# A change to a kernel

A Trainium2 kernel in raw Bass. Each change is traced through the code before it is run; then its result is given, and at the end why.

## The inputs

From the reference program:

~~~python
kernel_name = 'mk_conv_attn_hybrid_d2_conv_nchw128_r2_78ef41'
_drawn_inputs = setup_inputs
def setup_inputs(seed: int=0):
    np.random.seed(seed)
    _w = jnp.asarray
    def _rec_inputs():
        import jax
        import jax.numpy as jnp
        _gk = jax.random.key(seed)
        x = -0.0005207 + 1.001 * jax.random.normal(jax.random.fold_in(_gk, 1), (4, 64, 32, 32), jnp.float32)
        return x
    x = _rec_inputs()
    def _L0_conv_setup():
        import jax, jax.numpy as jnp
        import numpy as np
        B, C, H, W = (4, 64, 32, 32)
        MEDIA_C = 32
        key = jax.random.key(seed)
        ks = jax.random.split(key, 5)
        return {'x': jax.random.normal(ks[0], (B, C, H, W), dtype=jnp.float32), 'wq': jax.random.normal(ks[1], (MEDIA_C, C), dtype=jnp.float32) * (1.0 / np.sqrt(C)), 'wk': jax.random.normal(ks[2], (MEDIA_C, C), dtype=jnp.float32) * (1.0 / np.sqrt(C)), 'wv': jax.random.normal(ks[3], (MEDIA_C, C), dtype=jnp.float32) * (1.0 / np.sqrt(C)), 'wo': jax.random.normal(ks[4], (C, MEDIA_C), dtype=jnp.float32) * (1.0 / np.sqrt(MEDIA_C))}
    _L0_conv_all = _L0_conv_setup()
    _L0_conv_in = {k: v for k, v in _L0_conv_all.items() if k in ('wq', 'wk', 'wv', 'wo')}
    del _L0_conv_all
    def _L1_attn_setup():
        import jax, jax.numpy as jnp
        import numpy as np
        key = jax.random.key(seed)
        inputs = jax.random.normal(key, (4, 2048, 64), dtype=jnp.float32)
        return {'inputs': inputs}
    _L1_attn_all = _L1_attn_setup()
    _L1_attn_in = {k: v for k, v in _L1_attn_all.items() if k in ()}
    del _L1_attn_all
    def _L1_ffn_setup():
        import jax, jax.numpy as jnp
        import numpy as np
        B, N, D, C, E, K = (8, 4096, 64, 64, 8, 2)
        key = jax.random.key(seed)
        k0, k1, k2 = jax.random.split(key, 3)
        x = jax.random.normal(k0, (B, N, D), dtype=jnp.float32)
        router_w = jax.random.normal(k1, (D, E), dtype=jnp.float32) * 0.05
        router_b = jnp.zeros((E,), dtype=jnp.float32)
        expert_w = jax.random.normal(k2, (E, D, C), dtype=jnp.float32) * (1.0 / np.sqrt(D))
        expert_b = jnp.zeros((E, C), dtype=jnp.float32)
        return {'x': x, 'router_w': router_w, 'router_b': router_b, 'expert_w': expert_w, 'expert_b': expert_b}
    _L1_ffn_all = _L1_ffn_setup()
    _L1_ffn_in = {k: v for k, v in _L1_ffn_all.items() if k in ('router_w', 'router_b', 'expert_w', 'expert_b')}
    del _L1_ffn_all
    return {'x': x, 'L0_conv_wq': _L0_conv_in['wq'], 'L0_conv_wk': _L0_conv_in['wk'], 'L0_conv_wv': _L0_conv_in['wv'], 'L0_conv_wo': _L0_conv_in['wo'], 'L1_ffn_router_w': _L1_ffn_in['router_w'], 'L1_ffn_router_b': _L1_ffn_in['router_b'], 'L1_ffn_expert_w': _L1_ffn_in['expert_w'], 'L1_ffn_expert_b': _L1_ffn_in['expert_b']}
def setup_inputs(seed=0):
    import zlib
    import numpy as np
    out = dict(_drawn_inputs(seed))
    spreads = {'L1_ffn_router_b': (0.0, 0.1), 'L1_ffn_expert_b': (0.0, 0.274)}
    factors = {}
    for name, (base, spread) in spreads.items():
        noise = np.random.default_rng([zlib.crc32(name.encode()), seed]).standard_normal(out[name].shape)
        drawn = base * np.exp(spread * noise) if base else spread * noise
        out[name] = jnp.asarray(drawn.astype(out[name].dtype))
    for name, factor in factors.items():
        out[name] = (out[name] * factor).astype(out[name].dtype)
    return out
~~~

## The kernel

This version passes the check below. Parts that the changes do not touch are left out, as marked.

~~~python
from contextlib import ExitStack
import concourse.bass as bass
from concourse import mybir
ALU = mybir.AluOpType
ACT = mybir.ActivationFunctionType
AX = mybir.AxisListType
F32 = mybir.dt.float32
F32R = mybir.dt.float32r
F16 = mybir.dt.float16
P = 128
B, C, N, M, E = 4, 64, 1024, 32, 8
CHUNK = 512
T = N // P
EPS = 1e-5
ONE = M
ROW = 3 * M
ROOT_C = float(C) ** 0.5
SHIFT = float(C) / 2
RING = 3
ON_POOL = [0, 2]
ON_VECTOR = 3
SUM_ORDER = [1, 0, 3, 2]
MX_AT = [[], [0, 1], [2, 3], [4], [5], [6], [7], []]
FIRST = (["w3", "q", "k", "vx"] + [f"mx{i}" for i in range(T)] + ["mrow"] + [f"st{j}" for j in range(T)]
         + ["q+", "k+", "po", "vx+"])
BODY = []
LAST = []
for j in range(T):
    BODY += [f"s{j}"] + [f"mx{i}" for i in MX_AT[j]] + {5: ["yT-"], 7: ["mrow"]}.get(j, [])
    LAST += [f"s{j}"] + ["yT-"] * (j == 5)
for j in range(T):
    BODY += [f"st{j}"] + {5: ["wT"], 7: ["rt"]}.get(j, [])
BODY = [(name, n % RING) for n, name in enumerate(BODY)]
BODY += [("q+", 1), ("k+", 2), ("po", 0), ("e0", 1), ("e1", 0), ("vx+", 2), ("e3", 2), ("e2", 1)]
LAST += ["wT", "rt", "e0", "e1", "e2", "e3"]
LAST = [(name, n % RING) for n, name in enumerate(LAST)]
FIRST = [(name, n % RING) for n, name in enumerate(FIRST)]
def chunk(h):
    return slice(h * CHUNK, (h + 1) * CHUNK)
def use(uses, name):
    return [n for n, _ in uses].index(name)
def last_use(uses, buf):
    return ([n for n, b in uses if b == buf] or [None])[-1]
def col(tile):
    return (tile % 2) * CHUNK + (tile // 2) * P
def build(nc, x, wq, wk, wv, wo, rw, rb, ew, eb, out):
    ctx = ExitStack()
    with ctx:
        def sb(name, shape, dt=F32):
            return ctx.enter_context(nc.sbuf_tensor(name, shape, dt))
        def sem(name):
            return ctx.enter_context(nc.semaphore(name))
        ident = sb("ident", [P, P])
        ident_h = sb("ident_h", [P, P], F16)
        ident_r = sb("ident_r", [P, P], F32R)
        filler = sb("filler", [P, CHUNK], F16)
        minus_half = sb("minus_half", [P, T])
        shift = sb("shift", [P, 1])
        ramp = sb("ramp", [P, T, E])
        w3 = sb("w3", [ROW, 2, C])
        wo4 = sb("wo4", [C, 4, M])
        w1 = sb("w1", [P, 2, 3, M], F32R)
        w2 = sb("w2", [P, 2, 3, M], F32R)
        vx1 = sb("vx1", [P, M + C], F32R)
        vx2 = sb("vx2", [P, M + C], F32R)
        wo_blk = sb("wo_blk", [P, 2, C + 1])
        e_in = sb("e_in", [P, E, C])
        e1 = sb("e1", [P, E * C], F32R)
        e2 = sb("e2", [P, E * C], F32R)
        r_in = sb("r_in", [P, E])
        r12 = sb("r12", [P, 2, E], F32R)
        rb_all = sb("rb_all", [P, E])
        eb_in = sb("eb_in", [T * E, C])
        eb_blk = sb("eb_blk", [T * E, T, C])
        tile_mask = sb("tile_mask", [T * E, T])
        xin = sb("xin", [P, B + 1, N])
        xst = sb("xst", [P, N], F32R)
        qst = sb("qst", [P, N], F32R)
        kst = sb("kst", [P, N], F32R)
        qk_f = sb("qk_f", [P, N])
        val = sb("val", [P, T, C])
        xt = sb("xt", [P, T, C])
        rowmax = sb("rowmax", [P, T])
        nmax = sb("nmax", [P, T, ROW + 2], F32R)
        nmax_f = sb("nmax_f", [P, T])
        prob1 = sb("prob1", [P, 2, N])
        prob2 = sb("prob2", [P, 2, N])
        agg = sb("agg", [P, CHUNK])
        rinv1 = sb("rinv1", [P, T])
        tok1 = sb("tok1", [P, T, C])
        tdiv = sb("tdiv", [P, T, C])
        stats1 = sb("stats1", [P, T, 6])
        sm1 = sb("sm1", [P, 7, T])
        cen1 = sb("cen1", [P, T, C])
        u = sb("u", [P, T, C])
        uhl = sb("uhl", [P, T, 3, C], F16)
        zst = sb("zst", [P, N], F16)
        zsw = sb("zsw", [P, N], F16)
        rsum2 = sb("rsum2", [P, T])
        rinv2 = sb("rinv2", [P, T])
        att2 = sb("att2", [P, CHUNK])
        tok2 = sb("tok2", [P, T, C])
        odiv = sb("odiv", [P, T, C])
        stats2 = sb("stats2", [P, T, 6])
        sm2 = sb("sm2", [P, 7, T])
        cen2 = sb("cen2", [P, T, C])
        wdup = sb("wdup", [P, T, 2, C])
        wst = sb("wst", [P, N], F32R)
        lg_1 = sb("lg_1", [P, T, E])
        lg = sb("lg", [P, T, E])
        top8 = sb("top8", [P, T, E])
        cand = sb("cand", [P, 2, T, E])
        cand2 = sb("cand2", [P, T, E])
        landing = sb("landing", [P, 1])
        pick1 = sb("pick1", [P, T, E])
        pick2 = sb("pick2", [P, T, E])
        gm = sb("gm", [P, 7, T])
        gate = sb("gate", [P, 2 * T, E])
        gate_t = sb("gate_t", [T * E, P])
        prod = sb("prod", [P, T // 2, E, 2, C])
        half = sb("half", [P, E // 2, 2, C])
        quart = sb("quart", [P, E // 4, 2, C])
        ysum = sb("ysum", [P, T, C])
        ybias = sb("ybias", [P, T, C])
        yres = sb("yres", [P, T, C])
        y = sb("y", [P, T, C])
        ob = sb("ob", [P, CHUNK])
        ring = ctx.enter_context(nc.psum_tensor("ring", [P, RING, 2, CHUNK], F32))
        acc1 = ctx.enter_context(nc.psum_tensor("acc1", [P, CHUNK], F32))
        acc2 = ctx.enter_context(nc.psum_tensor("acc2", [P, CHUNK], F32))
        s_fill = sem("ring_filled")
        s_const = sem("const_ready")
        s_filler = sem("filler_ready")
        s_pool = sem("pool_step")
        s_shift = sem("shift_ready")
        s_w3 = sem("w3_loaded")
        s_wol = sem("wo_loaded")
# ... lines 138 to 177 left out
        s_oT = sem("att2_read")
        s_t2 = sem("rinv2_ready")
        s_tk2 = sem("tok2_ready")
# ... lines 181 to 200 left out
        s_tree = sem("tree_step")
        s_tail = sem("last_experts_summed")
        s_tail_v = sem("last_experts_summed_v")
        s_yT = sem("last_y_turned")
        s_y = sem("y_ready")
        s_ob = sem("out_ready")
        s_out = sem("out_stored")
        s_ob_free = sem("ob_free")
        RELEASE = {"w3": (s_wts, 3, 3), "q": (s_qks, 2, 2), "k": (s_qks, 2, 4), "vx": (s_vx, 2, 2),
                   "q+": (s_qf, 1, 1), "k+": (s_kf, 1, 1), "vx+": (s_vx, 2, 4),
                   "mrow": (s_mrow, 2, 2), "po": (s_po, 1, 1),
                   "wT": (s_ws, 2, 2), "rt": (s_lg, 1, 1), "yT-": (s_ob, 1, 2)}
        RELEASE.update({f"mx{i}": (s_mx, T, i + 1) for i in range(T)})
        RELEASE.update({f"st{j}": (s_p1, T, j + 1) for j in range(T)})
        RELEASE.update({f"s{j}": (s_p2, T, j + 1) for j in range(T)})
        RELEASE.update({f"e{g}": (s_prod, T // 2, T // 2 + g + 1) for g in range(T // 2)})
        NEXT = {"q+", "k+", "vx+", "mrow", "po"} | {f"mx{i}" for i in range(T)} | {f"st{j}" for j in range(T)}
        def release(name, part, i):
            s, per, at = RELEASE[name]
            image = i + (part == "body" and name in NEXT) - (name == "yT-")
            return s, image * per + at
        def place(part, name, i):
            uses = {"first": FIRST, "body": BODY, "last": LAST}[part]
            idx = use(uses, name)
            k = uses[idx][1]
            before = last_use(uses[:idx], k)
            if part == "first":
                return k, idx, (before, "first", 0) if before else None
            if part == "body":
                before = (before, "body", i) if before else (last_use(BODY, k), "body", i - 1)
                return k, len(FIRST) + i * len(BODY) + idx, before
            before = (before, "last", B - 1) if before else (last_use(BODY, k), "body", B - 2)
            return k, len(FIRST) + (B - 1) * len(BODY) + idx, before
        class Steps:
            def __init__(self, engine, s, per_image, b):
                self.engine, self.s, self.per, self.base, self.n = engine, s, per_image, b * per_image, 0
            def then(self, instruction):
                self.n += 1
                instruction.then_inc(self.s, 1)
                self.engine.wait_ge(self.s, self.base + self.n)
            def end(self):
                assert self.n == self.per, (self.n, self.per)
# ... lines 243 to 245 left out
            def load_x(b):
                for h in range(2):
                    sp.dma_start(xin[h * C:(h + 1) * C, b, :], x[b].rearrange("c h w -> c (h w)")).then_inc(s_x[b], 16)
# ... lines 249 to 263 left out
            def store(b, image):
                sp.wait_ge(s_ob, b + 2)
                for h in range(2):
                    sp.dma_start(image[:, h * CHUNK:(h + 1) * CHUNK], ob[h * C:(h + 1) * C, :]).then_inc(s_out, 16)
                sp.wait_ge(s_out, 2 * 16 * (b + 1))
                sp.sem_inc(s_ob_free, 1)
# ... lines 270 to 280 left out
        def _(pool):
# ... lines 282 to 290 left out
            pool.memset(minus_half[:, :], -0.5).then_inc(s_half, T // 2)
            pool.memset(y[:, :, :], 0.0).then_inc(s_y, 1)
            pool.memset(gate[:, T:2 * T, :], 0.0).then_inc(s_gbs, 1)
            pool.memset(xin[:, B, :], 0.0).then_inc(s_prod, T // 2)
            for e in range(E):
                last = pool.memset(ramp[:, :, e:e + 1], float(E - e))
            pool.memset(tile_mask[:, :], 1.0).then_inc(s_pool, 1)
            pool.wait_ge(s_pool, 2)
# ... lines 299 to 303 left out
            def rstd(b, s_ve, s_rs, sm):
                pool.wait_ge(s_ve, b + 1)
                pool.tensor_tensor(sm[:, 3, :], sm[:, 2, :], minus_half[:, :], ALU.pow).then_inc(s_rs, 1)
            def split_x(b, slot):
                pool.wait_ge(s_xr, b + 2)
                first = xst[C:P, :]
                pool.tensor_tensor(first, slot, first.bitcast(F32), ALU.subtract).then_inc(s_xs, 1)
                pool.wait_ge(s_xs, b + 2)
            def split_q(b):
                pool.wait_ge(s_qf, b)
                first = qst[M:2 * M, :]
                pool.tensor_tensor(first, qk_f[M:2 * M, :], first.bitcast(F32), ALU.subtract).then_inc(s_qks, 1)
                pool.wait_ge(s_qks, 2 * b + 3)
            def split_k(b):
                pool.wait_ge(s_kf, b)
                first = kst[2 * M:3 * M, :]
                pool.tensor_tensor(first, qk_f[2 * M:3 * M, :], first.bitcast(F32), ALU.subtract).then_inc(s_qks, 1)
                pool.wait_ge(s_qks, 2 * b + 4)
            def sum_pair(b, g, tree):
                pool.wait_ge(s_prod, (T // 2) * (b + 1) + g + 1)
                p = prod[:, g]
                pool.tensor_tensor(half[:, :, :, :], p[:, 0:E // 2], p[:, E // 2:E], ALU.add).then_inc(s_half, 1)
                pool.wait_ge(s_half, (T // 2) * (b + 1) + g + 1)
                tree.then(pool.tensor_tensor(quart[:, :, :, :], half[:, 0:E // 4], half[:, E // 4:E // 2], ALU.add))
                tree.then(pool.tensor_tensor(ysum[:, 2 * g:2 * g + 2, :], quart[:, 0], quart[:, 1], ALU.add))
            def residual(b, tree):
                tree.then(pool.tensor_tensor(yres[:, :, :], ysum[:, :, :], tok2[:, :, :], ALU.add))
                pool.wait_ge(s_gbs, b + 2)
                pool.tensor_tensor(y[:, :, :], yres[:, :, :], ybias[:, :, :], ALU.add).then_inc(s_y, 1)
            pool.wait_ge(s_const, 5)
            split_x(1, xin[C:P, 1, :])
# ... lines 335 to 338 left out
            with pool.Fori(0, B - 1) as i:
                pool.wait_ge(s_y, i + 1)
                split_x(i + 2, xin[C:P, bass.ds(i + 2, 1), :].rearrange("p a n -> p (a n)"))
                rstd(i, s_ve2, s_rs2, sm2)
# ... lines 343 to 363 left out
        def _(pe):
            def take(part, name, i):
                k, _, before = place(part, name, i)
                if before:
                    pe.wait_ge(*release(*before))
                return ring[:, k]
            def flat(buf):
                return buf.rearrange("p a n -> p (a n)")
# ... lines 372 to 384 left out
            def project_v(part, i, name):
                buf = take(part, name, i)
                for tile in range(T):
                    toks = xst[:, col(tile):col(tile) + P]
                    o = (tile % 4) * (M + C)
                    pe.matmul(buf[:, tile // 4, o:o + M + C], toks, vx1[:, :], start=True, stop=False)
                    mm = pe.matmul(buf[:, tile // 4, o:o + M + C], toks, vx2[:, :], start=False, stop=True)
                mm.then_inc(s_fill, 1)
            def max_scores(part, i, b, tile):
                buf = take(part, f"mx{tile}", i)
                if tile == 0:
                    pe.wait_ge(s_qks, 2 * (b + 2))
                for h in range(2):
                    mm = pe.matmul(buf[:, h, :], kst[0:ROW, col(tile):col(tile) + P], qst[0:ROW, h * CHUNK:(h + 1) * CHUNK],
                                   start=True, stop=True)
                mm.then_inc(s_fill, 1)
            def max_row(part, i, b):
                buf = take(part, "mrow", i)
                pe.wait_ge(s_nm, 2 * (b + 1))
                for tile in range(T):
                    c = col(tile)
                    mm = pe.matmul(flat(buf)[0:ROW + 2, c:c + P], nmax[:, tile, :], ident_r[:, :], start=True, stop=True)
                mm.then_inc(s_fill, 1)
            def scores1(part, i, b, j):
                buf = take(part, f"st{j}", i)
                if j == 0:
                    pe.wait_ge(s_mrow, 2 * (b + 1))
                for h in range(2):
                    mm = pe.matmul(buf[:, h, :], qst[0:ROW + 2, col(j):col(j) + P], kst[0:ROW + 2, h * CHUNK:(h + 1) * CHUNK],
                                   start=True, stop=True)
                mm.then_inc(s_fill, 1)
            def weigh(acc, stationary, prob, j, s_p, s_sum, b):
                pe.wait_ge(s_p, T * b + j + 1)
                for h in range(2):
                    mm = pe.matmul(acc[h * C:(h + 1) * C, :], stationary[:, j, :], prob[:, j % 2, h * CHUNK:(h + 1) * CHUNK],
                                   start=(j == 0), stop=(j == T - 1))
                if j == T - 1:
                    mm.then_inc(s_sum, 1)
            def project_out(part, i, b):
                buf = take(part, "po", i)
                pe.wait_ge(s_agg, b + 1)
                for t in range(4):
                    o = (t % 2) * 2 * (C + 1)
                    mm = pe.matmul(buf[:, t // 2, o:o + 2 * (C + 1)], agg[:, t * P:(t + 1) * P],
                                   wo_blk[:, :, :].rearrange("p h c -> p (h c)"), start=True, stop=True)
                mm.then_inc(s_fill, 1)
            def u_transposed(b):
                pe.wait_ge(s_gbs, b + 1)
                pe.wait_ge(s_uh, b + 1)
                pe.wait_ge(s_u, b + 1)
                for which, bank in ((1, acc2), (0, acc1)):
                    for tile in range(T):
                        c = col(tile)
                        mm = pe.transpose(bank[:, :].bitcast(F16)[:, c:c + P],
                                          uhl[:, tile, which:which + 2, :].rearrange("p a c -> p (a c)"), ident_h[:, :])
                    mm.then_inc(s_uT, 1)
            def scores2(part, i, b, j):
                buf = take(part, f"s{j}", i)
                if j == 0:
                    pe.wait_ge(s_z, 2 * (b + 1))
                z = zst[:, col(j):col(j) + P]
                for h in range(2):
                    pe.matmul(buf[:, h, :], z, zst[:, h * CHUNK:(h + 1) * CHUNK], start=True, stop=False)
                    mm = pe.matmul(buf[:, h, :], z, zsw[:, h * CHUNK:(h + 1) * CHUNK], start=False, stop=True)
                mm.then_inc(s_fill, 1)
            y_flat = y[:, :, :].rearrange("p t c -> p (t c)")
            def back_transposed(part, i, name, src, s_src, value):
                buf = take(part, name, i)
                pe.wait_ge(s_src, value)
                for t in range(4):
                    mm = pe.transpose(buf[:, 0, t * P:(t + 1) * P], src[:, t * P:(t + 1) * P], ident[:, :])
                mm.then_inc(s_fill, 1)
            def att2_transposed(b):
                pe.wait_ge(s_att2, b + 1)
                for t in range(4):
                    mm = pe.transpose(acc2[:, t * P:(t + 1) * P], att2[:, t * P:(t + 1) * P], ident[:, :])
                mm.then_inc(s_o, 1)
            def w_transposed(part, i, b):
                buf = take(part, "wT", i)
                for h in range(2):
                    pe.wait_ge(s_w, 2 * b + h + 1)
                    for tile in range(h, T, 2):
                        c = col(tile)
                        mm = pe.transpose(flat(buf)[:, c:c + P], wdup[:, tile].rearrange("p a c -> p (a c)"), ident[:, :])
                    mm.then_inc(s_fill if h else s_wT, 1)
            def route(part, i, b):
                buf = take(part, "rt", i)
                pe.wait_ge(s_ws, 2 * (b + 1))
                for tile in range(T):
                    toks = wst[:, col(tile):col(tile) + P]
                    mm = pe.matmul(buf[:, 0, tile * 2 * E:(tile + 1) * 2 * E], toks, r12[:, :, :].rearrange("p a e -> p (a e)"),
                                   start=True, stop=True)
                mm.then_inc(s_fill, 1)
            def experts(part, i, b, g):
                buf = take(part, f"e{g}", i)
                for h in range(2):
                    toks = wst[:, col(2 * g + h):col(2 * g + h) + P]
                    pe.matmul(buf[:, h, :], toks, e1[:, :], start=True, stop=False)
                    mm = pe.matmul(buf[:, h, :], toks, e2[:, :], start=False, stop=True)
                mm.then_inc(s_fill, 1)
            def gates_transposed(b):
                pe.wait_ge(s_oT, b + 1)
                pe.wait_ge(s_gate, b + 1)
                pe.transpose(acc2[:, 0:P], gate[:, :, :].rearrange("p t e -> p (t e)"), ident[:, :]).then_inc(s_gT, 1)
            def expert_bias(b):
                pe.wait_ge(s_gt, b + 1)
                pe.matmul(acc2[:, :], gate_t[:, :], eb_blk[:, :, :].rearrange("p t c -> p (t c)"),
                          start=True, stop=True).then_inc(s_gb, 1)
            def keep_clock(n):
                for _ in range(n):
                    pe.matmul(acc1[:, :], filler[:, 0:P], filler[:, :], start=True, stop=True)
            pe.wait_ge(s_filler, 1)
            keep_clock(9)
            buf = take("first", "w3", 0)
            pe.wait_ge(s_const, 2)
            pe.wait_ge(s_w3, 3 * 16)
            pe.transpose(buf[:, 0, 0:ROW], w3[:, :, :].rearrange("p a c -> p (a c)"), ident[0:ROW, 0:ROW]).then_inc(s_fill, 1)
            keep_clock(2)
            pe.wait_ge(s_wts, 3)
            project_qk("first", 0, 0, 0, "q")
            project_qk("first", 0, 0, 1, "k")
            project_v("first", 0, "vx")
            for tile in range(T):
                max_scores("first", 0, 0, tile)
                if tile >= RING - 1:
                    keep_clock(2)
            pe.wait_ge(s_wol, 2 * 16)
            pe.transpose(acc2[:, 0:C], wo4[:, :, :].rearrange("p a m -> p (a m)"), ident[0:C, 0:C]).then_inc(s_woT, 1)
            keep_clock(7)
            max_row("first", 0, 0)
            keep_clock(3)
            for j in range(T):
                scores1("first", 0, 0, j)
                if j:
                    weigh(acc1, val, prob1, j - 1, s_p1, s_av1, 0)
            project_qk("first", 0, 1, 0, "q+")
            weigh(acc1, val, prob1, T - 1, s_p1, s_av1, 0)
            project_qk("first", 0, 1, 1, "k+")
            pe.wait_ge(s_wblk, 2)
            project_out("first", 0, 0)
            project_v("first", 0, "vx+")
            pe.wait_ge(s_es, 3)
            keep_clock(26)
            u_transposed(0)
            for k in range(RING):
                pe.wait_ge(*release(last_use(FIRST, k), "first", 0))
            with pe.Fori(0, B - 1) as i:
                for j in range(T):
                    scores2("body", i, i, j)
                    for tile in MX_AT[j]:
                        max_scores("body", i, i + 1, tile)
                    if j == 7:
                        max_row("body", i, i + 1)
                    if j:
                        weigh(acc2, u, prob2, j - 1, s_p2, s_av2, i)
                    if j == 5:
                        back_transposed("body", i, "yT-", y_flat, s_y, i + 1)
                weigh(acc2, u, prob2, T - 1, s_p2, s_av2, i)
                scores1("body", i, i + 1, 0)
                for j in range(1, T):
                    scores1("body", i, i + 1, j)
                    if j == 1:
                        att2_transposed(i)
                    if j == 7:
                        route("body", i, i)
                    weigh(acc1, val, prob1, j - 1, s_p1, s_av1, i + 1)
                    if j == 5:
                        w_transposed("body", i, i)
                project_qk("body", i, i + 2, 0, "q+")
                weigh(acc1, val, prob1, T - 1, s_p1, s_av1, i + 1)
                project_qk("body", i, i + 2, 1, "k+")
                project_out("body", i, i + 1)
                gates_transposed(i)
                experts("body", i, i, 0)
                experts("body", i, i, 1)
                expert_bias(i)
                project_v("body", i, "vx+")
                keep_clock(4)
                experts("body", i, i, 3)
                keep_clock(4)
                u_transposed(i + 1)
                experts("body", i, i, 2)
            b = B - 1
            for j in range(T):
                scores2("last", b, b, j)
                if j:
                    weigh(acc2, u, prob2, j - 1, s_p2, s_av2, b)
                if j == 5:
                    back_transposed("last", b, "yT-", y_flat, s_y, b + 1)
            weigh(acc2, u, prob2, T - 1, s_p2, s_av2, b)
            att2_transposed(b)
            keep_clock(28)
            w_transposed("last", b, b)
            keep_clock(4)
            route("last", b, b)
            experts("last", b, b, 0)
            experts("last", b, b, 1)
            experts("last", b, b, 2)
            gates_transposed(b)
            experts("last", b, b, 3)
            pe.wait_ge(s_tk2, B)
            pe.wait_ge(s_gt, B)
            for t in SUM_ORDER:
                part_sum = (acc1, acc2)[t // 2][:, t % 2 * P:(t % 2 + 1) * P]
                pe.matmul(part_sum, tok2[:, 2 * t:2 * t + 2, :].rearrange("p h c -> p (h c)"), ident[:, :], start=True, stop=False)
                pe.matmul(part_sum, eb_blk[:, 2 * t:2 * t + 2, :].rearrange("p h c -> p (h c)"), gate_t[:, :],
                          start=False, stop=False)
                if t in ON_POOL or t == ON_VECTOR:
                    if t in ON_POOL:
                        pe.wait_ge(s_tail, ON_POOL.index(t) + 1)
                    else:
                        pe.wait_ge(s_tail_v, 1)
                    mm = pe.matmul(part_sum, ysum[:, 2 * t:2 * t + 2, :].rearrange("p h c -> p (h c)"), ident[:, :],
                                   start=False, stop=True)
                else:
                    pe.wait_ge(s_prod, (T // 2) * B + t + 1)
                    for e in range(E):
                        mm = pe.matmul(part_sum, prod[:, t, e].rearrange("p h c -> p (h c)"), ident[:, :],
                                       start=False, stop=(e == E - 1))
                mm.then_inc(s_yT, 1)
        @block.scalar
        def _(act):
            def filled(part, name, i):
                k, n, _ = place(part, name, i)
                act.wait_ge(s_fill, n + 1)
                return ring[:, k]
            def flat(buf):
                return buf.rearrange("p a n -> p (a n)")
            def round_x(slot):
                act.activation(xst[:, :], slot, ACT.Copy).then_inc(s_xr, 1)
            def round_qk(part, i, name, dst):
                act.activation(dst[0:ROW, :], flat(filled(part, name, i))[0:ROW, :], ACT.Copy)
            def keep_whole(part, i, name, rows, s):
                buf = filled(part, name, i)
                act.activation(qk_f[rows, :], flat(buf)[rows, :], ACT.Copy).then_inc(s, 1)
            def values(part, i, b, name):
                buf = filled(part, name, i)
                b4 = buf[:, :, 0:4 * (M + C)].rearrange("p a (t c) -> p a t c", c=M + C)
                act.activation(val[:, :, 0:M].rearrange("p (a t) c -> p a t c", a=2), b4[:, :, :, 0:M],
                               ACT.Copy).then_inc(s_vx, 1)
                act.wait_ge(s_tk1, b)
                act.activation(xt[:, :, :].rearrange("p (a t) c -> p a t c", a=2), b4[:, :, :, M:M + C],
                               ACT.Copy).then_inc(s_vx, 1)
            def max_row(part, i):
                buf = filled(part, "mrow", i)
                act.activation(kst[ROW:ROW + 2, 0:CHUNK], buf[ROW:ROW + 2, 0, :], ACT.Copy).then_inc(s_mrow, 1)
            def exp1(part, i, j):
                act.activation(prob1[:, j % 2, :], flat(filled(part, f"st{j}", i)), ACT.Exp).then_inc(s_p1, 1)
            def exp2(part, i, j):
                act.activation(prob2[:, j % 2, :], flat(filled(part, f"s{j}", i)), ACT.Exp, bias=shift[:, :],
                               accum_out=rsum2[:, j:j + 1]).then_inc(s_p2, 1)
            def copy_sums(dst, src, s_sum, b, s_ready):
                act.wait_ge(s_sum, b + 1)
                act.activation(dst, src, ACT.Copy).then_inc(s_ready, 1)
            def copy_high(b):
                act.wait_ge(s_un, b + 1)
                act.activation(uhl[:, :, 2, :], u[:, :, :], ACT.Copy).then_inc(s_uh, 1)
            def stack_swapped(b):
                act.wait_ge(s_uT, 2 * b + 1)
                act.activation(zsw[:, :], acc2[:, :].bitcast(F16), ACT.Copy).then_inc(s_z, 1)
            def round_w(part, i, b):
                k, used, _ = place(part, "wT", i)
                for h in range(2):
                    if h:
                        act.wait_ge(s_fill, used + 1)
                    else:
                        act.wait_ge(s_wT, b + 1)
                    act.activation(wst[:, h * CHUNK:(h + 1) * CHUNK], ring[:, k, h, :], ACT.Copy).then_inc(s_wr, 1)
            def gap_exp(b):
                act.wait_ge(s_gap, b + 1)
                act.activation(gm[:, 3, :], gm[:, 2, :], ACT.Exp).then_inc(s_eg, 1)
            def copy_gates(b):
                act.wait_ge(s_gT, b + 1)
                act.activation(gate_t[:, :], acc2[0:T * E, 0:P], ACT.Copy).then_inc(s_gt, 1)
            def result(part, name, i, image):
                buf = filled(part, name, i)
                act.wait_ge(s_ob_free, image + 1)
                act.activation(ob[:, :], buf[:, 0, :], ACT.Copy).then_inc(s_ob, 1)
            act.wait_ge(s_x[0], 32)
            for h in range(2):
                act.activation(xst[:, chunk(h)], xin[:, 0, chunk(h)], ACT.Copy).then_inc(s_xr, 1)
            buf = filled("first", "w3", 0)
            for r in range(3):
                act.activation(w1[:, :, r, :], buf[:, 0, 0:2 * M].rearrange("p (a m) -> p a m", a=2), ACT.Copy).then_inc(s_wr1, 1)
            act.activation(vx1[:, 0:M], buf[:, 0, 2 * M:3 * M], ACT.Copy).then_inc(s_wr1, 1)
            for name, dst, s_rounded in (("q", qst, s_qr), ("k", kst, s_kr)):
                k, used, _ = place("first", name, 0)
                for h in range(2):
                    if h == 0:
                        act.wait_ge(s_qk0, 1 if name == "q" else 2)
                    else:
                        act.wait_ge(s_fill, used + 1)
                    act.activation(dst[0:ROW, chunk(h)], ring[0:ROW, k, h, :], ACT.Copy).then_inc(s_rounded, 1)
            values("first", 0, 0, "vx")
            act.wait_ge(s_x[1], 32)
            round_x(xin[:, 1, :])
            act.wait_ge(s_ew, (5 + T) * 16)
            act.activation(e1[:, :], e_in[:, :, :].rearrange("p e c -> p (e c)"), ACT.Copy).then_inc(s_er, 1)
            act.activation(r12[:, 0, :], r_in[:, :], ACT.Copy).then_inc(s_er, 1)
            max_row("first", 0)
            for j in range(T):
                exp1("first", 0, j)
            round_qk("first", 0, "q+", qst)
            copy_sums(agg[:, :], acc1[:, :], s_av1, 0, s_agg)
            keep_whole("first", 0, "q+", slice(M, 2 * M), s_qf)
            round_qk("first", 0, "k+", kst)
            keep_whole("first", 0, "k+", slice(2 * M, 3 * M), s_kf)
            values("first", 0, 1, "vx+")
            copy_high(0)
            stack_swapped(0)
            for b in range(2, B):
                act.wait_ge(s_x[b], 32)
            with act.Fori(0, B - 1) as i:
                for j in range(T - 1):
                    exp2("body", i, j)
                    if j == 4:
                        round_x(xin[:, bass.ds(i + 2, 1), :].rearrange("p a n -> p (a n)"))
                result("body", "yT-", i, i)
                exp2("body", i, T - 1)
                max_row("body", i)
                copy_sums(att2[:, :], acc2[:, :], s_av2, i, s_att2)
                for j in range(T):
                    exp1("body", i, j)
                    if j == 5:
                        round_w("body", i, i)
                gap_exp(i)
                round_qk("body", i, "q+", qst)
                copy_sums(agg[:, :], acc1[:, :], s_av1, i + 1, s_agg)
                keep_whole("body", i, "q+", slice(M, 2 * M), s_qf)
                round_qk("body", i, "k+", kst)
                copy_gates(i)
                keep_whole("body", i, "k+", slice(2 * M, 3 * M), s_kf)
                values("body", i, i + 2, "vx+")
                copy_sums(ybias[:, :, :].rearrange("p t c -> p (t c)"), acc2[:, :], s_gb, i, s_gbs)
                copy_high(i + 1)
                stack_swapped(i + 1)
            b = B - 1
            for j in range(T):
                exp2("last", b, j)
                if j == 6:
                    result("last", "yT-", b, b)
            copy_sums(att2[:, :], acc2[:, :], s_av2, b, s_att2)
            round_w("last", b, b)
            gap_exp(b)
            copy_gates(b)
            act.wait_ge(s_ob_free, B + 1)
            for half_sum in range(2):
                act.wait_ge(s_yT, 2 * (half_sum + 1))
                cols = slice(half_sum * CHUNK // 2, (half_sum + 1) * CHUNK // 2)
                act.activation(ob[:, cols], (acc1, acc2)[half_sum][:, 0:CHUNK // 2], ACT.Copy).then_inc(s_ob, 1)
        @block.vector
        def _(dve):
            def filled(part, name, i):
                k, n, _ = place(part, name, i)
                dve.wait_ge(s_fill, n + 1)
                return ring[:, k]
            def flat(buf):
                return buf.rearrange("p a n -> p (a n)")
            def wide(a, n):
                return a.unsqueeze(2).to_broadcast([P, T, n])
            def row_max(part, i, tile):
                dve.tensor_reduce(rowmax[:, tile:tile + 1], flat(filled(part, f"mx{tile}", i)), AX.X, ALU.max).then_inc(s_mx, 1)
            def negate_max(b):
                dve.wait_ge(s_mx, T * (b + 1))
                hi = nmax[:, :, ROW:ROW + 1]
                rm = rowmax[:, :].unsqueeze(2)
                dve.tensor_scalar(hi, rm, -1.0, None, ALU.mult).then_inc(s_nm, 1)
                dve.wait_ge(s_nm, 2 * b + 1)
                dve.scalar_tensor_tensor(out=nmax[:, :, ROW + 1:ROW + 2], in0=rm, scalar=-1.0, in1=hi.bitcast(F32),
                                         op0=ALU.mult, op1=ALU.subtract).then_inc(s_nm, 1)
            def max_row(part, i):
                buf = filled(part, "mrow", i)
                dve.tensor_copy(kst[ROW:ROW + 2, CHUNK:N], buf[ROW:ROW + 2, 1, :]).then_inc(s_mrow, 1)
            def tokens1(part, i, b):
                buf = filled(part, "po", i)
                po = buf[:, :, 0:4 * (C + 1)].rearrange("p a (t c) -> p a t c", c=C + 1)
                r4 = rinv1[:, :].rearrange("p (a t) -> p a t", a=2).unsqueeze(3)
                dve.reciprocal(r4, po[:, :, :, C:C + 1]).then_inc(s_t1, 1)
                dve.wait_ge(s_t1, b + 1)
                dve.tensor_tensor(tdiv[:, :, :].rearrange("p (a t) c -> p a t c", a=2), po[:, :, :, 0:C],
                                  r4.to_broadcast([P, 2, 4, C]), ALU.mult).then_inc(s_po, 1)
                dve.wait_ge(s_po, b + 1)
                dve.wait_ge(s_vx, 2 * b + 2)
                dve.tensor_tensor(tok1[:, :, :], tdiv[:, :, :], xt[:, :, :], ALU.add).then_inc(s_tk1, 1)
            def norm_stats(tok, s_tok, stats, sm, cen, s_ln, s_ve, s_cen, b):
                dve.wait_ge(s_tok, b + 1)
                ln = Steps(dve, s_ln, 3, b)
                for tile in range(T):
                    last = dve.bn_stats(stats[:, tile, :], tok[:, tile, :])
                ln.then(last)
                mean_e, var_e, mean_o, var_o = (stats[:, :, k] for k in (1, 2, 4, 5))
                dve.tensor_tensor(sm[:, 0, :], mean_e, mean_o, ALU.subtract)
                dve.scalar_tensor_tensor(out=sm[:, 4, :], in0=var_e, scalar=C * EPS, in1=var_o, op0=ALU.add, op1=ALU.add)
                ln.then(dve.tensor_tensor(sm[:, 1, :], mean_e, mean_o, ALU.add))
                dve.scalar_tensor_tensor(out=sm[:, 5, :], in0=sm[:, 0, :], scalar=C / 4.0, in1=sm[:, 0, :],
                                         op0=ALU.mult, op1=ALU.mult)
                ln.then(dve.tensor_scalar(sm[:, 6, :], sm[:, 1, :], -ROOT_C / 2, None, ALU.mult))
                ln.end()
                dve.tensor_tensor(sm[:, 2, :], sm[:, 4, :], sm[:, 5, :], ALU.add).then_inc(s_ve, 1)
                dve.scalar_tensor_tensor(out=cen[:, :, :], in0=tok[:, :, :], scalar=ROOT_C, in1=wide(sm[:, 6, :], C),
                                         op0=ALU.mult, op1=ALU.add).then_inc(s_cen, 1)
            def normalize1(b):
                dve.wait_ge(s_cen1, b + 1)
                dve.wait_ge(s_rs1, b + 1)
                dve.tensor_tensor(u[:, :, :], cen1[:, :, :], wide(sm1[:, 3, :], C), ALU.mult).then_inc(s_un, 1)
                dve.wait_ge(s_un, b + 1)
                dve.tensor_copy(uhl[:, :, 0, :], u[:, :, :]).then_inc(s_uh1, 1)
                dve.wait_ge(s_uh1, b + 1)
                dve.tensor_tensor(uhl[:, :, 1, :], u[:, :, :], uhl[:, :, 0, :], ALU.subtract).then_inc(s_u, 1)
            def stack_u(b):
                dve.wait_ge(s_uT, 2 * b + 2)
                dve.tensor_copy(zst[:, :], acc1[:, :].bitcast(F16)).then_inc(s_z, 1)
            def tokens2(b):
                dve.wait_ge(s_p2, T * (b + 1))
                dve.reciprocal(rinv2[:, :], rsum2[:, :]).then_inc(s_t2, 1)
                dve.wait_ge(s_t2, b + 1)
                dve.wait_ge(s_o, b + 1)
                dve.tensor_tensor(odiv[:, :, :], acc2[:, :].rearrange("p (t c) -> p t c", c=C), wide(rinv2[:, :], C),
                                  ALU.mult).then_inc(s_oT, 1)
                dve.wait_ge(s_oT, b + 1)
                dve.tensor_tensor(tok2[:, :, :], odiv[:, :, :], tok1[:, :, :], ALU.add).then_inc(s_tk2, 1)
            def normalize2(b):
                dve.wait_ge(s_cen2, b + 1)
                dve.wait_ge(s_rs2, b + 1)
                for h in range(2):
                    tiles = slice(h, T, 2)
                    shape = [P, T // 2, 2, C]
                    dve.tensor_tensor(wdup[:, tiles, :, :], cen2[:, tiles, :].unsqueeze(2).to_broadcast(shape),
                                      sm2[:, 3, tiles].unsqueeze(2).unsqueeze(3).to_broadcast(shape), ALU.mult).then_inc(s_w, 1)
            def split_w(part, i, b):
                k, _, _ = place(part, "wT", i)
                for h in range(2):
                    dve.wait_ge(s_wr, 2 * b + h + 1)
                    lo = wst[C:P, h * CHUNK:(h + 1) * CHUNK]
                    dve.tensor_tensor(lo, ring[C:P, k, h, :], lo.bitcast(F32), ALU.subtract).then_inc(s_ws, 1)
            def top2(part, i, b):
                buf = filled(part, "rt", i)
                parts = buf[:, 0, 0:2 * T * E].rearrange("p (t a e) -> p t a e", a=2, e=E)
                dve.tensor_tensor(lg_1[:, :, :], parts[:, :, 0, :],
                                  rb_all[:, :].unsqueeze(1).to_broadcast([P, T, E]), ALU.add).then_inc(s_lg1, 1)
                dve.wait_ge(s_lg1, b + 1)
                dve.tensor_tensor(lg[:, :, :], parts[:, :, 1, :], lg_1[:, :, :], ALU.add).then_inc(s_lg, 1)
                dve.wait_ge(s_lg, b + 1)
                top = Steps(dve, s_top, 9, b)
                dve.tensor_copy(landing[:, :], lg[:, 0, 0:1])
                for tile in range(T):
                    last = dve.max(top8[:, tile, :], lg[:, tile, :])
                top.then(last)
                dve.tensor_tensor(gm[:, 2, :], top8[:, :, 1], top8[:, :, 0], ALU.subtract).then_inc(s_gap, 1)
                both = lg[:, :, :].unsqueeze(1).to_broadcast([P, 2, T, E])
                top.then(dve.tensor_tensor(cand[:, :, :, :], both, top8[:, :, 0:2].rearrange("p t n -> p n t").unsqueeze(3)
                                           .to_broadcast([P, 2, T, E]), ALU.is_equal))
                top.then(dve.tensor_tensor(cand[:, :, :, :], cand[:, :, :, :],
                                           ramp[:, :, :].unsqueeze(1).to_broadcast([P, 2, T, E]), ALU.mult))
                top.then(dve.tensor_reduce(gm[:, 0, :], cand[:, 0, :, :], AX.X, ALU.max))
                top.then(dve.tensor_tensor(pick1[:, :, :], cand[:, 0, :, :], wide(gm[:, 0, :], E), ALU.is_equal))
                dve.scalar_tensor_tensor(out=cand2[:, :, :], in0=pick1[:, :, :], scalar=-2.0 * E, in1=cand[:, 1, :, :],
                                         op0=ALU.mult, op1=ALU.add)
                dve.wait_ge(s_eg, b + 1)
                top.then(dve.tensor_scalar(gm[:, 4, :], gm[:, 3, :], 1.0, None, ALU.add))
                dve.tensor_reduce(gm[:, 1, :], cand2[:, :, :], AX.X, ALU.max)
                top.then(dve.reciprocal(gm[:, 5, :], gm[:, 4, :]))
                dve.tensor_tensor(pick2[:, :, :], cand2[:, :, :], wide(gm[:, 1, :], E), ALU.is_equal)
                top.then(dve.tensor_tensor(gm[:, 6, :], gm[:, 3, :], gm[:, 5, :], ALU.mult))
                dve.tensor_tensor(pick2[:, :, :], pick2[:, :, :], wide(gm[:, 6, :], E), ALU.mult)
                top.then(dve.tensor_tensor(pick1[:, :, :], pick1[:, :, :], wide(gm[:, 5, :], E), ALU.mult))
                top.end()
                dve.tensor_tensor(gate[:, 0:T, :], pick1[:, :, :], pick2[:, :, :], ALU.add).then_inc(s_gate, 1)
            def weigh_experts(part, i, b, g):
                buf = filled(part, f"e{g}", i)
                if g == 0:
                    dve.wait_ge(s_gate, b + 1)
                dve.wait_ge(s_half, (T // 2) * b + g + 1)
                gates = gate[:, 2 * g:2 * g + 2, :].unsqueeze(3).to_broadcast([P, 2, E, C])
                dve.tensor_tensor(prod[:, g].rearrange("p e h c -> p h e c"), buf.rearrange("p h (e c) -> p h e c", c=C),
                                  gates, ALU.mult).then_inc(s_prod, 1)
            dve.memset(filler[:, :], 1.0).then_inc(s_filler, 1)
            dve.wait_ge(s_const, 2)
            dve.tensor_copy(ident_r[:, :], ident[:, :])
            dve.tensor_tensor(vx1[:, M:M + C], ident[:, 0:C], ident[:, C:P], ALU.add).then_inc(s_wts, 1)
            dve.memset(qst[ROW:ROW + 2, :].bitcast(F32), 1.0)
            dve.memset(shift[:, :], -SHIFT).then_inc(s_shift, 1)
            def split_x0(h):
                dve.wait_ge(s_xr, h + 1)
                lo = xst[C:P, chunk(h)]
                dve.tensor_tensor(lo, xin[C:P, 0, chunk(h)], lo.bitcast(F32), ALU.subtract).then_inc(s_xs, 1)
            split_x0(0)
            buf = filled("first", "w3", 0)
            dve.wait_ge(s_wr1, 4)
            dve.tensor_tensor(w2[:, :, :, :], buf[:, 0, 0:2 * M].rearrange("p (a m) -> p a m", a=2).unsqueeze(2)
                              .to_broadcast([P, 2, 3, M]), w1[:, :, :, :].bitcast(F32), ALU.subtract).then_inc(s_wts, 1)
            dve.memset(vx2[:, M:M + C].bitcast(F32), 0.0)
            dve.tensor_tensor(vx2[:, 0:M], buf[:, 0, 2 * M:3 * M], vx1[:, 0:M].bitcast(F32), ALU.subtract).then_inc(s_wts, 1)
            split_x0(1)
            for name, dst, rows, s_rounded in (("q", qst, slice(M, 2 * M), s_qr), ("k", kst, slice(2 * M, 3 * M), s_kr)):
                k, _, _ = place("first", name, 0)
                for h in range(2):
                    dve.wait_ge(s_rounded, h + 1)
                    lo = dst[rows, chunk(h)]
                    dve.tensor_tensor(lo, ring[rows, k, h, :], lo.bitcast(F32), ALU.subtract).then_inc(s_qks, 1)
            for tile in range(T):
                row_max("first", 0, tile)
            dve.wait_ge(s_const, 4)
            negate_max(0)
            max_row("first", 0)
            dve.wait_ge(s_woT, 1)
            for h in range(2):
                dve.memset(wo_blk[h * C + ONE:h * C + ONE + 1, h, C:C + 1], 1.0)
                dve.tensor_copy(wo_blk[h * C:(h + 1) * C, h, 0:C], acc2[h * C:(h + 1) * C, 0:C]).then_inc(s_wblk, 1)
            dve.tensor_copy(ident_h[:, :], ident[:, :])
            dve.wait_ge(s_er, 2)
            dve.tensor_tensor(e2[:, :], e_in[:, :, :].rearrange("p e c -> p (e c)"), e1[:, :].bitcast(F32),
                              ALU.subtract).then_inc(s_es, 1)
            dve.tensor_tensor(r12[:, 1, :], r_in[:, :], r12[:, 0, :].bitcast(F32), ALU.subtract).then_inc(s_es, 1)
            dve.wait_ge(s_const, 5)
            dve.tensor_tensor(eb_blk[:, :, :], eb_in[:, :].unsqueeze(1).to_broadcast([T * E, T, C]),
                              tile_mask[:, :].unsqueeze(2).to_broadcast([T * E, T, C]), ALU.mult).then_inc(s_es, 1)
            tokens1("first", 0, 0)
            norm_stats(tok1, s_tk1, stats1, sm1, cen1, s_ln1, s_ve1, s_cen1, 0)
            normalize1(0)
            stack_u(0)
            with dve.Fori(0, B - 1) as i:
                for tile in range(T):
# ... lines 908 to 926 left out
            normalize2(b)
            split_w("last", b, b)
            top2("last", b, b)
            for g in range(T // 2):
                weigh_experts("last", b, b, g)
            t = ON_VECTOR
            dve.wait_ge(s_prod, (T // 2) * B + t + 1)
            dve.tensor_reduce(ysum[:, 2 * t:2 * t + 2, :], prod[:, t].rearrange("p e h c -> p h c e"), AX.X,
                              ALU.add).then_inc(s_tail_v, 1)
_INS = ["x", "L0_conv_wq", "L0_conv_wk", "L0_conv_wv", "L0_conv_wo", "L1_ffn_router_w", "L1_ffn_router_b",
        "L1_ffn_expert_w", "L1_ffn_expert_b"]
def kernel(**inputs):
# ... lines 939 to 944 left out
    for name in _INS:
        a = _np.ascontiguousarray(inputs[name])
        arrays[f"in_{name}"] = a
        args.append(nc.dram_tensor(f"in_{name}", a.shape, _mybir.dt.from_np(a.dtype), kind="ExternalInput").ap())
    shape = inputs["x"].shape
    args.append(nc.dram_tensor("out_0", shape, _mybir.dt.float32, kind="ExternalOutput").ap())
# ... lines 951 to 953 left out
~~~

## The check

Each version is built for the chip and then run in the instruction-level simulator with its race detector on. The run must end, and the outputs must be finite and agree with the reference within bounds. A version can fail by a data race, a semaphore race, a deadlock, NaN or inf, wrong values, a read of memory that it has not written, or a refusal by the build. The simulator fills memory that was never written with NaN and refuses most reads of bytes that still belong to an earlier tile.

## Change 1, to the kernel above

~~~diff
--- before.py
+++ after.py
@@ -27,12 +27,12 @@
 LAST = []
 for j in range(T):
     BODY += [f"s{j}"] + [f"mx{i}" for i in MX_AT[j]] + {5: ["yT-"], 7: ["mrow"]}.get(j, [])
-    LAST += [f"s{j}"] + ["yT-"] * (j == 5)
+    LAST += [f"s{j}"]
 for j in range(T):
     BODY += [f"st{j}"] + {5: ["wT"], 7: ["rt"]}.get(j, [])
 BODY = [(name, n % RING) for n, name in enumerate(BODY)]
 BODY += [("q+", 1), ("k+", 2), ("po", 0), ("e0", 1), ("e1", 0), ("vx+", 2), ("e3", 2), ("e2", 1)]
-LAST += ["wT", "rt", "e0", "e1", "e2", "e3"]
+LAST += ["yT-", "wT", "rt", "e0", "e1", "e2", "e3"]
 LAST = [(name, n % RING) for n, name in enumerate(LAST)]
 FIRST = [(name, n % RING) for n, name in enumerate(FIRST)]
 def chunk(h):
@@ -569,18 +569,19 @@
                 scores2("last", b, b, j)
                 if j:
                     weigh(acc2, u, prob2, j - 1, s_p2, s_av2, b)
-                if j == 5:
-                    back_transposed("last", b, "yT-", y_flat, s_y, b + 1)
             weigh(acc2, u, prob2, T - 1, s_p2, s_av2, b)
             att2_transposed(b)
-            keep_clock(28)
+            back_transposed("last", b, "yT-", y_flat, s_y, b + 1)
+            keep_clock(26)
             w_transposed("last", b, b)
             keep_clock(4)
             route("last", b, b)
             experts("last", b, b, 0)
             experts("last", b, b, 1)
             experts("last", b, b, 2)
+            keep_clock(8)
             gates_transposed(b)
+            keep_clock(5)
             experts("last", b, b, 3)
             pe.wait_ge(s_tk2, B)
             pe.wait_ge(s_gt, B)
@@ -721,9 +722,8 @@
             b = B - 1
             for j in range(T):
                 exp2("last", b, j)
-                if j == 6:
-                    result("last", "yT-", b, b)
             copy_sums(att2[:, :], acc2[:, :], s_av2, b, s_att2)
+            result("last", "yT-", b, b)
             round_w("last", b, b)
             gap_exp(b)
             copy_gates(b)
@@ -802,6 +802,7 @@
                 dve.tensor_tensor(odiv[:, :, :], acc2[:, :].rearrange("p (t c) -> p t c", c=C), wide(rinv2[:, :], C),
                                   ALU.mult).then_inc(s_oT, 1)
                 dve.wait_ge(s_oT, b + 1)
+                dve.wait_ge(s_y, b + 1)
                 dve.tensor_tensor(tok2[:, :, :], odiv[:, :, :], tok1[:, :, :], ALU.add).then_inc(s_tk2, 1)
             def normalize2(b):
                 dve.wait_ge(s_cen2, b + 1)
~~~

### Trace

1. The diff, hunk by hunk.
 - `LAST` loses "yT-" after s5 and gains it between s7 and "wT"; this moves ring buffers (index mod 3) and s_fill counts.
 - PE last part: `back_transposed("last", ...)` moves behind `att2_transposed(b)`; it reads `y_flat`, waits s_y, writes a ring buffer. `keep_clock(28)` becomes 26. `keep_clock(8)` and `keep_clock(5)` are added around `gates_transposed(b)`; they write acc1.
 - ACT last part: `result("last", "yT-", b, b)` moves behind `copy_sums(att2...)`; it touches ob, s_ob, s_ob_free.
 - DVE `tokens2`: a new `dve.wait_ge(s_y, b + 1)` stands before the tok2 write, in body and last.

2. Ring positions. Old LAST: s0..s5 at 0..5, yT- 6, s6 7, s7 8, wT 9. New: s0..s7 at 0..7, yT- 8, wT 9, rt 10, e0..e3 11..14. The length is 15 either way, so wT onward keep their buffers: wT 0, rt 1, e0 2, e1 0, e2 1, e3 2. s6 takes buffer 0, s7 takes 1, yT- takes 2. `place` derives all three engines' values from this table.

3. Does PE issue order match LAST? PE: s0..s7, att2_transposed (acc2, s_o), yT-, wT, rt, e0, e1, e2, gates (acc2, s_gT), e3. Each ring use increments s_fill once: back_transposed by `mm.then_inc(s_fill, 1)`, w_transposed on h=1 only. The nth increment is therefore the nth entry, and the order agrees.

4. Releases in the last part.
 - s6 at index 6, buffer 0: the previous use is s3, (s_p2, 8, 4), so PE waits 3*8+4 = 28, met by exp2 j=3.
 - s7, buffer 1: s4, value 29.
 - yT-, buffer 2: s5, value 30, met by exp2 j=5.
 - wT, buffer 0: s6, value 31. rt, buffer 1: s7, value 32.
 - e0, buffer 2: yT-, `(s_ob, 1, 2)` with image 3 − 1 = 2, value 4.
 - e1: wT, s_ws 2*3+2 = 8. e2: rt, s_lg 4. e3: e0, s_prod 4*3+4+0+1 = 17.

 Is s_ob = 4 the last-part result? Body results i = 0, 1, 2 give three increments. `store` waits `b + 2`, and the release base `at = 2` with image i−1 puts body trip 0 at value 1; hence in the body, yT- at trip i releases at i + 1. Last: 3 + 1 = 4, the fourth increment. This agrees provided the count begins at 0.

5. ACT order. New: exp2 0..7, copy_sums(att2), result, round_w, gap_exp, copy_gates. copy_sums waits s_av2 ≥ 4, set by PE's final `weigh(acc2...)`, which needs exp2 j=7 only. PE then does att2_transposed, waiting s_att2 ≥ 4, which copy_sums supplies. Next yT-, needing s_y ≥ 4. `result` waits fill n+1 and s_ob_free ≥ b+1 = 4, given by the sync queue's stores.

 Is s_ob_free satisfied without the new result? `store(b)` increments it after waiting s_ob ≥ b+2. The initial value of s_ob_free and the store arguments are in left-out lines. The number and order of result calls are unchanged, so the sync queue sees the same sequence of s_ob increments. round_w waits s_wT ≥ 4, which PE gives after yT-; nothing in that chain points back to result.

6. The new wait in tokens2. s_y: the pool memset of y increments it to 1; each `residual(b)` adds 1, giving b+2. tokens2(b) waits b+1: for b=0 the memset, for b=3 residual(2), value 4. Where does residual(b) sit in the pool program? Its call is in left-out lines, but the pool loop begins trip i with `pool.wait_ge(s_y, i + 1)`, so by then residual(i−1) has been issued in trip i−1 or earlier. PE also waits s_y ≥ i+1 in body trip i at j=5 for yT-, before its `att2_transposed(i)`. s_y ≥ i+1 is therefore met in the body ahead of s_o, and the wait adds no dependency there. In last, pool's residual(2) needs ysum from sum_pair of image 2, which needs s_prod from weigh_experts(2) on DVE, in trip 2, ahead of tokens2(3). It also waits `s_gbs ≥ 4` from ACT's ybias copy in trip 2 (initial 1 plus three copies). Neither waits on tokens2(3).

 Could ybias be overwritten, or does the wait cycle? ACT trip 2 copies ybias after expert_bias(2), all of it earlier than the last part. No cycle.

7. Why that wait is needed: residual(b−1) on Pool reads tok2 (`yres = ysum + tok2`), and tokens2(b) rewrites tok2. Formerly in last, yT- ran before att2_transposed and DVE's `wait_ge(s_o, b+1)` implied s_y ≥ 4. With yT- now behind att2_transposed, s_o no longer implies it. The added wait carries the order directly: the y add increments at s_y = 4, after yres was awaited by `tree.then`. tok2 is closed.

8. What else did the early yT- order? PE's s_y wait now comes after s_o. Other buffers of residual(2): ysum, yres, y, ybias.
 - ysum: the last image's pair sums run on Pool after residual(2) in the same program, whose read of ysum `tree.then` has awaited. DVE writes `ysum[:, 6:8]` at the end, after tokens2(3) on DVE, which waited s_y ≥ 4.
 - ybias: ACT does not write it in last.
 - gate: written by DVE top2 after tokens2.
 - prod: weigh_experts(3) waits s_half.

 The race reaches for y itself: is there a residual(3)? The final image goes through SUM_ORDER matmuls and acc1/acc2, and residual(3) is not needed by the printed code; its absence from the left-out pool tail cannot be seen. If y had a writer there it would have to run after tok2(3).

9. Bank accesses of the moved transpose. yT- writes ring buffer 2, `buf[:, 0, ...]`, 512 fp32 columns, one bank. Its previous reader is exp2 j=5 (awaited at 30). `result` reads bank `ring[:,2,0]` after s_fill. e0 writes buffer 2 after s_ob ≥ 4. Does PE hang on s_ob = 4? ACT's result needs only yT- and the store; PE's e0 follows. w_transposed and route run before e0 and need DVE normalize2, split_w and ACT round_w. ACT blocks on `s_ob_free ≥ 4` in result, that is on store of image 1 finishing, a sync matter. Fine.

10. keep_clock(8), (5) in acc1. Who else uses acc1 there? Last reader: copy_sums(agg, acc1, s_av1, 3) in body trip 2, then u_transposed(3) writes acc1 as F16 and DVE `stack_u(3)` reads it (s_z). scores2("last") j=0 waits s_z ≥ 8, which covers both stack copies (2 per image). The existing keep_clock(26) rests on the same wait. After the fillers, SUM_ORDER 1, 0 writes acc1 with start=True in columns P..2P then 0..P; ACT reads acc1 only after s_yT ≥ 2. Only PE touches acc1 between, and matmuls complete in program order.

 Does start=True for part 0 clear part 1's has_written bits? Group 1 has ended by then; group order is sequential, unaffected by this diff.

11. acc2: att2_transposed writes it after copy_sums read (s_att2); tokens2 reads it and s_oT guards gates_transposed. Does delaying tokens2 alter this? s_oT comes from odiv, before the new wait. No change.

12. att2/ob: result writes ob after s_ob_free ≥ 4, and the final writes wait s_ob_free ≥ 5, which demands store of image 2, which in turn waits on s_ob = 4. s_ob increments remain ordered in ACT's queue. No semaphore gains a second incrementing engine, and no new reset appears.

13. Weighing. The riskiest access is the tok2 overwrite against residual(2) on Pool, closed by `dve.wait_ge(s_y, b + 1)`. Ring tables follow the PE order, and no wait cycle was found; the unseen pool and sync lines are the remaining doubt. The forecast is a pass.

Verdict before the run: it passes the check (chance of passing: 88 in 100).

### Result

The version passed the check.

## Why change 1 passed

A near version failed with a data race:

~~~text
RaceCondition: Single-core race (core 0)
WRITE(tok2) without proper synchronization with prior op READ(tok2) which is Pool instruction #87, but this WRITE is only synchronized with Pool instructions through #73.
Prior Instruction I-254 :  PL TensorTensor wait:S[tree_step]>=R[Pool_tmp_251] out=[dt.float32@yres_set:[[512, 128], [1, 512]]] in=[dt.float32@ysum_set:[[512, 128], [1, 512]], dt.float32@tok2_set:[[512, 128], [1, 512]]] op=AluOpType.add  update:S[tree_step]++1
[cut]
~~~

From that version to this one:

~~~diff
--- before.py
+++ after.py
@@ -803,4 +803,5 @@
                                   ALU.mult).then_inc(s_oT, 1)
                 dve.wait_ge(s_oT, b + 1)
+                dve.wait_ge(s_y, b + 1)
                 dve.tensor_tensor(tok2[:, :, :], odiv[:, :, :], tok1[:, :, :], ALU.add).then_inc(s_tk2, 1)
             def normalize2(b):
~~~

The place most easily broken is `tok2`. On Pool, `residual(b)` reads it in `tree.then(pool.tensor_tensor(yres[:, :, :], ysum[:, :, :], tok2[:, :, :], ALU.add))`; on the Vector engine, `tokens2` rewrites it for the next image. Before the change, PE's last part ran `back_transposed("last", b, "yT-", y_flat, s_y, b + 1)` ahead of `att2_transposed(b)`, so `dve.wait_ge(s_o, b + 1)` also implied that `residual(2)` had finished.

The change puts yT- behind `att2_transposed(b)`, and that implied order is gone. `dve.wait_ge(s_y, b + 1)` restores it directly. For b = 3 it needs s_y at 4: one from the memset of `y`, three from residuals 0 to 2. The `y` add that increments s_y follows the `yres` add, which `tree.then` has awaited.

The near version lacks only that line. Its message names WRITE(tok2) against the Pool TensorTensor I-254, out `yres_set`, in `ysum_set` and `tok2_set`: the first add of `residual`. The write was synchronized with Pool only through #73, while the read is #87. The rule, from the code and the message: a rewrite on another engine must wait on a semaphore that follows the read.

On a chip. No chip run of this version is shown, and a pass in the simulator leaves that open.

The trace in hindsight. The forecast was right. Step 7 decided it: it found the lost implication through s_o and the wait that replaces it, and the near version's message names that same pair.

The printed lines show no step of the trace to be false. Step 12's "waits on s_ob = 4" agrees with `store`, whose wait of `b + 2` is 4 for b = 2, and with `release`: body trip 0's result is value `1`, since image 0 − 1 = −1 plus 2, trip 2's is 3 and the last's is 4. Counted from 0, as in step 4, trip 0's result carries the `y` that the memset zeroed, so `store(0)` needs 2, the result of trip 1. The calls of `store` are in left-out lines.

The doubts on the left-out Pool and sync lines in steps 5, 6 and 8 are settled for the simulator by the pass.

To carry over. When a consumer's wait is moved later on one engine, list the rewrites on other engines that were ordered only through it, and check that each still stands behind a wait of its engine, at the rewrite or earlier, on a semaphore raised after the last read.
